# A change to a kernel

A Trainium2 kernel in raw Bass. Each change is traced through the code before it is run; then its result is given, and at the end why.

## The inputs

From the reference program:

~~~python
kernel_name = 'mk_gnn_resnorm_d4_gnn_r32_95d23c'
~~~

The reference program's inputs, by name, type and shape:

~~~text
x: float32 [3125, 128]
src: int32 [100000]
dst: int32 [100000]
L0_gnn_W1: float32 [128, 256]
L0_gnn_b1: float32 [128]
L0_gnn_g1: float32 [128]
L0_gnn_be1: float32 [128]
L0_gnn_W2: float32 [128, 128]
L0_gnn_b2: float32 [128]
L0_gnn_g2: float32 [128]
L0_gnn_be2: float32 [128]
L1_gnn_W_fwd: float32 [128, 128]
L1_gnn_b_fwd: float32 [128]
L1_gnn_W_bwd: float32 [128, 128]
L1_gnn_b_bwd: float32 [128]
L2_gnn_Wi: float32 [128, 128]
L2_gnn_bi: float32 [128]
L2_gnn_A: float32 [128, 128]
L2_gnn_Wp: float32 [128, 130]
L3_gnn_Wq: float32 [128, 128]
L3_gnn_bq: float32 [128]
L3_gnn_Wk: float32 [128, 128]
L3_gnn_bk: float32 [128]
L3_gnn_Wv: float32 [128, 128]
L3_gnn_bv: float32 [128]
L3_gnn_Wo: float32 [128, 128]
L3_gnn_bo: float32 [128]
~~~

## The kernel

This version passes the check below. Parts that the changes do not touch are left out, as marked.

~~~python
import concourse.bass as bass
from concourse import mybir
from contextlib import ExitStack
P = 128
N = 3125
NB = -(-N // P)
NP = NB * P
E = 100000
GE = 512
NG = -(-E // GE)
EP = NG * GE
NT = EP // P
UE = 2 * GE
NU = EP // UE
PE_EDGES = 256
NPAIR = EP // PE_EDGES
WP = 98
WN = 32
NWIN = NP // WN
SUB = NP // 4
HALF = SUB // 2
LAST = E - (NG - 1) * GE
EPS = 1e-5
CENTER = NP // 2
CW = 391
NC = -(-N // CW)
VW = NC * CW
BANK = 512
MAX_GROUPS = ((0, 4, 446, 0), (4, 3, 448, 4 * 446))
SPARE = (2, 6)
assert 4 * 446 + 3 * 448 == VW
CHUNKS = [(c, min(BANK, NP - c)) for c in range(0, NP, BANK)]
H = 8
HD = P // H
QUADS = 2
HQ = H // QUADS
HW = 32
QK_SLOTS = ((0, 0), (0, 1), (1, 0), (1, 1), (0, 2), (2, 0))
KQK = len(QK_SLOTS) * HD
MASKED = -1e30
HALVES = (slice(0, 3 * BANK), slice(3 * BANK, NP))
SC = 5
GNN_LAYERS = 4
NORM = 11.4
EXP_BITS = 0x7F800000
EXP_ONE = 1 << 23
PAIR0 = 512
VISIT0 = 64
RING = 5
PAIRS = 4
OHD = 4
ROWS = 4
def gnn(nc, ins, out):
    f32, bf16, f16, i32 = mybir.dt.float32, mybir.dt.bfloat16, mybir.dt.float16, mybir.dt.int32
    ALU = mybir.AluOpType
    ACT = mybir.ActivationFunctionType
    AX = mybir.AxisListType
    ds = bass.ds
    a_table = nc.dram_tensor("a_table", (NP, 2 * P), f16).ap()
    a_edges = nc.dram_tensor("a_edges", (NG, P, 2 * GE), f16).ap()
    r1_edges = nc.dram_tensor("r1_edges", (P, EP), f32).ap()
    c_parts = nc.dram_tensor("c_parts", (2 * NP, NP), bf16).ap()
    dst_half = nc.dram_tensor("dst_half", (WP, EP // WP), f16).ap()
    c_whole = nc.dram_tensor("c_whole", (NP, NP), f32).ap()
    pair_rows = nc.dram_tensor("pair_rows", (2, WP, NPAIR // WP), i32).ap()
    unit_rows = nc.dram_tensor("unit_rows", (2, WP, NU // WP), i32).ap()
    block_rows = nc.dram_tensor("block_rows", (2, NWIN), i32).ap()
    qk_parts = nc.dram_tensor("qk_parts", (6, P, NP), bf16).ap()
    head_sums = nc.dram_tensor("head_sums", (QUADS, P, NP), f32).ap()
    flag_row = nc.dram_tensor("flag_row", (P, 1), f32).ap()
# ... lines 71 to 76 left out
    with ctx:
        def sem(name):
            return ctx.enter_context(nc.semaphore(name))
        at = [-(-nc.sbuf_base // 64) * 64]
        size = {f32: 4, i32: 4, bf16: 2, f16: 2}
        def sb(name, shape, dt):
            n = size[dt]
            for s in shape[1:]:
                n *= s
            t = nc.alloc_sbuf_tensor_at(name, shape, dt, offset=at[0])
            at[0] += -(-n // 64) * 64
            assert at[0] <= nc.sbuf_usable_end, (name, at[0])
            return t
# ... lines 90 to 94 left out
        W = {n: sb(n, [P, a.shape[1]], f32) for n, a in ins.items() if n[0] == "W"}
        V = {n: sb(n, [P, 1], f32) for n, a in ins.items() if n[0] == "v"}
# ... lines 97 to 142 left out
        def below_top():
            assert at[0] <= top, at[0]
# ... lines 145 to 168 left out
        over = sb("over", [P, NWIN], f32)
# ... lines 170 to 234 left out
        psum = ctx.enter_context(nc.psum_tensor("psum", [P, 8 * BANK], f32))
        def bank(j, n=BANK):
            return psum[:, j * BANK:j * BANK + n]
# ... lines 238 to 253 left out
        S = {n: sem(n) for n in names}
# ... lines 255 to 270 left out
        def after(eng, s, n):
            if not (isinstance(n, int) and n <= 0):
                eng.wait_ge(s, n)
        def hold(name, eng, s, n):
            eng.wait_ge(s, n)
            eng.sem_inc(held[name], 1)
        def unit(eng, g):
            word = eng.value_load(unit_tab[0:1, 3, ds(g, 1)], min_val=0, max_val=(VISIT0 + NB * NU) * 1024)
            def number(value, least, most):
                return nc.s_assert_within(eng.snap(value), least, most)
            return (number(word & 31, 0, NB - 1), number((word >> 5) & 31, 1, NB),
                    number(word >> 10, 0, VISIT0 + NB * NU))
        def window(eng, w, done_pairs):
            word = eng.value_load(block_tab[0:1, 3, ds(w, 1)], min_val=0, max_val=NPAIR * 512 + NPAIR)
            first = nc.s_assert_within(eng.snap(word & 511), 0, NPAIR - 2)
            end = nc.s_assert_within(eng.snap(word >> 9), 2, NPAIR)
            if done_pairs is None:
                before = eng.value_load(block_tab[0:1, 2, ds(w, 1)], min_val=PAIR0 - NPAIR, max_val=PAIR0 + NWIN * NPAIR)
            else:
                before = nc.s_assert_within(eng.snap((done_pairs - first) & 65535), PAIR0 - NPAIR, PAIR0 + NWIN * NPAIR)
            return first, end, before
        def slot_again(n, slots, j, u):
            before = u - slots if u >= slots else max(w for w in range(n) if w % slots == u % slots) - n
            return j * n + (before + 1 + n)
        def step_slot(k):
            return 3 if k == NB - 1 else k % 3
        def steps_before(j, k):
            last = k - 3 if 3 <= k < NB - 1 else (-1 if k == NB - 1 else k - 4)
            return j * (2 * NB) + (2 * (last + 1) + 2 * NB)
        def stepped(name, eng, i):
            steps[name] += 1
            i.then_inc(step[name], 1)
            eng.wait_ge(step[name], steps[name])
        def stage_end(name, eng, last):
            if last is None:
                eng.sem_inc(done[name], 1)
            else:
                last.then_inc(done[name], 1)
        def stage_skip(name, eng):
            eng.sem_inc(done[name], 1)
            passed[name] += 1
        def stage_start(name, eng):
            passed[name] += 1
            for e in done:
                eng.wait_ge(done[e], passed[name])
        roots = dict(act=0, dve=0)
        def root_act(act, to, of, bias):
            n = roots["act"] = roots["act"] + 1
            act.wait_ge(S["root_asked"], n)
            nc.scalar.activation(to, of, ACT.Sqrt, bias=bias).then_inc(S["root_made"], 1)
        def root_dve(dve, to):
            n = roots["dve"] = roots["dve"] + 1
            dve.sem_inc(S["root_asked"], 1)
            dve.wait_ge(S["root_made"], n)
            stepped("dve", dve, nc.vector.reciprocal(to, to))
# ... lines 326 to 342 left out
        def norm_act(act):
            n = norms["act"] = norms["act"] + 1
            act.wait_ge(S["ln_dve"], 3 * n - 1)
            nc.scalar.activation(z[:, :], y[:, :], ACT.Square).then_inc(S["ln_sq"], 1)
            act.wait_ge(S["ln_psum"], 3 * n - 1)
            root_act(act, rstd[:, :], bank(7, NB), eps1[:, 0:1])
        def norm_dve(dve):
            n = norms["dve"] = norms["dve"] + 1
            dve.sem_inc(S["ln_dve"], 1)
            dve.wait_ge(S["ln_psum"], 3 * n - 2)
            nc.vector.tensor_tensor(y[:, :], y[:, :], psum[:, 0:NP], ALU.subtract).then_inc(S["ln_dve"], 1)
            root_dve(dve, rstd[:, :])
            dve.sem_inc(S["ln_dve"], 1)
            dve.wait_ge(S["ln_psum"], 3 * n)
            nc.vector.tensor_tensor(x[:, :], y[:, :], psum[:, 0:NP], ALU.mult).then_inc(done["dve"], 1)
# ... lines 358 to 401 left out
            def load_counts(q, transposed):
                with sp.Fori(0, steps_sp) as i:
                    for r in range(RING):
                        hold("sp", sp, S["c_used"], steps_sp * (RING * q) + i * RING + (r + 1))
                        if transposed:
                            sp.dma_start_transpose(
                                c_ring[:, r, :],
                                c_parts[ds((i // RING) * NP, NP), ds((i % RING) * (RING * P) + r * P, P)]
                            ).then_inc(c_loaded[r], 16)
                        else:
                            sp.dma_start(c_ring[:, r, :], c_parts[ds(i * (RING * P) + r * P, P), :]
                                         ).then_inc(c_loaded[r], 16)
            stage_start("sp", sp)
            def fetch_r1(i):
                for s in range(2):
                    after(sp, h2_psum[4], 2 * i + s - 1)
                    sp.dma_start(r1_in[:, s, :], r1_edges[:, ds((2 * i + s) * UE, UE)]).then_inc(r1_loaded[s], 16)
# ... lines 419 to 441 left out
                def load_masks(i):
                    for r in range(RING):
                        if not isinstance(i, int):
                            hold("sp", sp, S["s_free"],
                                 i * (RING * 2 * HQ) + ((r + 1 - RING) * 2 * HQ + 2 + quad * NB * 2 * HQ))
                        sp.dma_start_transpose(mask[:, r, :], c_parts[0:NP, ds(i * (RING * P) + r * P, P)]
                                               ).then_inc(mask_loaded[r], 16)
# ... lines 449 to 463 left out
                                         "(k p) t -> p k t", p=P)).then_inc(full_loaded[w % 3], 16)
                stage_end("sp", sp, None)
            stage_start("sp", sp)
            for h in range(H):
                quad, row = h // HQ, (h % HQ) * HW
                sp.dma_start(y[h * HD:(h + 1) * HD, 0:VW], head_sums[quad, row:row + HD, 0:VW]).then_inc(S["sums_back"], 16)
                sp.dma_start(z[h:h + 1, 0:VW], head_sums[quad, row + HD:row + HD + 1, 0:VW]).then_inc(S["sums_back"], 16)
            stage_end("sp", sp, None)
            stage_start("sp", sp)
            for b in range(NB):
                rows = min(P, N - b * P)
                sp.wait_ge(S["out_sb"], b + 1)
                sp.dma_start(out[b * P:b * P + rows, :], y[0:rows, b * P:(b + 1) * P]).then_inc(S["out_stored"], 16)
            sp.wait_ge(S["out_stored"], 16 * NB)
        @block.gpsimd
        def _(pool):
            g = nc.gpsimd
            stepped("pool", pool, g.memset(identf[:, :], 0.0))
            stepped("pool", pool, g.memset(identb[:, :], 0.0))
            for m in (identf, identb):
                g.affine_select(out=m[:, :], in_=m[:, :], compare_op=ALU.not_equal, fill=1.0, base=0,
                                pattern=[[-1, P]], channel_multiplier=1)
            pool.wait_ge(loaded, 16 * len(ins))
            for m, sign in ((W["Wp"], 1), (W["WpT"], -1)):
                g.affine_select(out=m[:, :], in_=m[:, :], compare_op=ALU.is_ge, fill=0.0, base=-1,
                                pattern=[[sign, P]], channel_multiplier=-sign)
            g.memset(onesb[:, :], 1.0)
            g.memset(zerosb[:, :], 0.0)
            g.memset(eps1[:, :], EPS)
            g.memset(far[:, :], -MASKED)
            g.iota(nodeid[:, :], pattern=[[P, 1]], base=0, channel_multiplier=1,
                   allow_small_or_imprecise_dtypes=True)
            g.iota(nodec[:, :], pattern=[[P, NB]], base=-CENTER, channel_multiplier=1,
                   allow_small_or_imprecise_dtypes=True)
            g.iota(window_at[:, :], pattern=[[-P, NWIN]], base=0, channel_multiplier=0,
                   allow_small_or_imprecise_dtypes=True)
            g.iota(iota_row[:, :], pattern=[[1, P]], base=0, channel_multiplier=0,
                   allow_small_or_imprecise_dtypes=True)
            g.iota(iota_sub[:, :], pattern=[[1, SUB]], base=0, channel_multiplier=0,
                   allow_small_or_imprecise_dtypes=True)
            g.iota(win[:, 0, :], pattern=[[-1, NPAIR]], base=NPAIR, channel_multiplier=0,
                   allow_small_or_imprecise_dtypes=True)
            g.iota(win[:, 1, :], pattern=[[1, NPAIR]], base=1, channel_multiplier=0,
                   allow_small_or_imprecise_dtypes=True)
            g.iota(iota[:, :], pattern=[[1, NP]], base=-CENTER, channel_multiplier=0,
                   allow_small_or_imprecise_dtypes=True).then_inc(S["consts_ready"], 1)
            stage_end("pool", pool, None)
            stage_start("pool", pool)
            for _ in range(2):
                stage_skip("pool", pool)
            def take_rows(i, s):
                g.tensor_copy(gidx[:, s, :], src_i[:, ds(16 * i + 4 * s, 4)]).then_inc(S["row_sb"], 1)
            def gather(i, more, windows=None):
                for s in range(4):
                    if windows is not None:
                        hold("pool", pool, S["window_done"], windows + s)
                    if s < 3:
                        take_rows(i, s + 1)
                    elif more:
                        take_rows(i + 1, 0)
                    after(pool, gat_free[s], i)
                    hold("pool", pool, S["row_sb"], 4 * i + s + 1)
                    for k in range(4):
                        if k % 2 == 0 and (s or not isinstance(i, int) or i):
                            hold("pool", pool, gathered[(2 * s + k // 2 - 2) % 8], 32 * i + (32 if s else 0))
                        g.indirect_dma_start(gat[:, s, 2 * k * P:2 * (k + 1) * P], None, a_table,
                                             bass.IndirectOffsetOnAxis(ap=gidx[:, s, k:k + 1], axis=0)
                                             ).then_inc(gathered[2 * s + k // 2], 16)
            take_rows(0, 0)
            gather(0, True)
            gather(1, True)
            with pool.Fori(1, 14) as i:
                gather(2 * i, True, 7 * i - 2)
                gather(2 * i + 1, True, 7 * i + 2)
            with pool.Fori(28, NG // 4 - 1) as i:
                gather(i, True)
            gather(NG // 4 - 1, False)
            stage_end("pool", pool, None)
            for n in range(4, 7):
                stage_start("pool", pool)
                if n == 4:
                    pool.wait_ge(S["bn2_ready"], 1)
                    pool.sem_inc(S["agg_added"], VISIT0)
                    def add_sums(i):
                        for s in range(2):
                            first, end, before = unit(pool, 2 * i + s)
                            with pool.Fori(first, end) as b:
                                hold("pool", pool, S["agg_taken"], before + b + 1)
                                hold("pool", pool, S["agg_added"], before + b)
                                g.tensor_tensor(y[:, ds(b * P, P)], y[:, ds(b * P, P)], visit_sum[:, :], ALU.add
                                                ).then_inc(S["agg_added"], 1)
                    with pool.Fori(0, NU // 2) as i:
                        add_sums(i)
                stage_end("pool", pool, None)
            stage_start("pool", pool)
            stepped("pool", pool, g.memset(selh[:, :], 1.0))
            stepped("pool", pool, g.affine_select(out=selh[:, :], in_=selh[:, :], compare_op=ALU.is_ge, fill=0.0,
                                                  base=0, pattern=[[1, P]], channel_multiplier=-HD))
            stepped("pool", pool, g.affine_select(out=selh[:, :], in_=selh[:, :], compare_op=ALU.is_ge, fill=0.0,
                                                  base=HD - 1, pattern=[[-1, P]], channel_multiplier=HD))
            stepped("pool", pool, g.memset(qp[KQK:P, :, :], 1.0))
            stepped("pool", pool, g.memset(vaug[:, :, :, :], 0.0))
            g.memset(vaug[:, :, :, HD:HD + 1], 1.0).then_inc(S["vaug_ready"], 1)
            stage_end("pool", pool, None)
            for quad in range(QUADS):
                stage_start("pool", pool)
                stage_end("pool", pool, None)
                stage_start("pool", pool)
                stage_end("pool", pool, None)
            stage_start("pool", pool)
            stage_end("pool", pool, None)
            stage_start("pool", pool)
        @block.scalar
        def _(act):
            a = nc.scalar
            act.wait_ge(S["prep_ready"], 1)
            a.activation(y[:, :], z[:, :], ACT.Square, accum_out=ab_norms[:, 0:1])
            a.activation(squares[:, :], W["W1"][:, :], ACT.Square, accum_out=ab_norms[:, 1:2]
                         ).then_inc(S["squares_ready"], 1)
            act.wait_ge(S["squares_psum"], 1)
            a.activation(ab_norms[:, :], bank(5, 2), ACT.Sqrt, scale=float(P)).then_inc(S["norms_ready"], 1)
            act.wait_ge(S["prep_ready"], 3)
            for b in range(NB):
                act.wait_ge(S["ab_ready"], b + 1)
                o = (b % 4) * BANK
                a.activation(a_parts[:, b, 0, :], psum[:, o:o + P], ACT.Copy, scale=ab_up[:, 0:1].bitcast(f32))
                a.activation(b_parts[:, 0, b * P:(b + 1) * P], psum[:, o + P:o + 2 * P], ACT.Copy,
                             scale=ab_up[:, 0:1].bitcast(f32)).then_inc(S["ab_high"], 1)
            act.wait_ge(S["ab_high"], NB)
            act.wait_ge(S["weff_ready"], 1)
            a.activation(wtmp[:, 0, :], weff[:, :], ACT.Abs, accum_out=vec[:, 9:10]).then_inc(S["weff_abs"], 1)
            act.wait_ge(S["weff_ready"], 2)
            for k, (of, n) in enumerate(((weff, P), (W["WiT"], P), (V["v_bi"], 1), (W["Wfb"], 2 * P),
                                             (V["v_g2"], 1), (V["v_be2"], 1))):
                after(act, S["squares_ready"], k and k + 1)
                a.activation(squares[:, 0:n], of[:, 0:n], ACT.Square, accum_out=norms4[:, k:k + 1]
                             ).then_inc(S["squares_ready"], 1)
            act.wait_ge(S["squares_psum"], 2)
            a.activation(norms4[:, :], bank(5, 6), ACT.Sqrt, scale=float(P)).then_inc(S["norms_ready"], 1)
            act.wait_ge(S["norms_ready"], 2)
            stage_end("act", act, None)
            stage_start("act", act)
            def evict(i, q):
                w = 4 * i + q
                act.wait_ge(S["window_done"], w + 1)
                after(act, c_stored[q], i * 48)
                after(act, S["deg_used"], w + (1 - ROWS))
                o = 2 * (q % 2) * BANK
                both = psum[:, o:o + 2 * BANK].rearrange("p (h c) -> p h c", h=2)[:, :, 0:HALF]
                a.activation(row_counts[:, ds(w, 1)], psum[:, o + BANK + HALF:o + BANK + HALF + 1], ACT.Copy)
                a.activation(c_hi[:, q, :].rearrange("p (h c) -> p h c", h=2), both, ACT.Copy)
                a.activation(c_sum[:, q, :].rearrange("p (h c) -> p h c", h=2), both, ACT.Copy
                             ).then_inc(S["evicted"], 1)
                hold("act", act, S["evicted"], w + 1)
                act.dma_start(whole_rows[ds(w * P, P), :], c_sum[:, q, :]).then_inc(c_stored[q], 16)
                act.dma_start(count_rows[ds(w * P, P), :], c_hi[:, q, :]).then_inc(c_stored[q], 16)
            def store_low(w, q):
                hold("act", act, S["lo_made"], w + 1)
                act.dma_start(count_rows[ds(w * P + 4 * NP, P), :], c_lo[:, q, :]).then_inc(c_stored[q], 16)
                after(act, S["over_ready"], w)
                a.activation(over_out[:, :], c_lo[:, q, :], ACT.Square, accum_out=over[:, ds(w, 1)]
                             ).then_inc(S["over_ready"], 1)
            def evict_four(i):
                for q in range(4):
                    evict(i, q)
                    if not (isinstance(i, int) and q < 2):
                        store_low(4 * i + (q - 2), (q - 2) % 4)
            evict_four(0)
            with act.Fori(1, NWIN // 4) as i:
                evict_four(i)
            for w in (NWIN - 2, NWIN - 1):
                store_low(w, w % 4)
            act.wait_ge(S["deg_used"], NWIN)
            for half in range(2):
                last = a.activation(degs[:, half * HALF:(half + 1) * HALF], bank(6 + half, HALF)[0:4, :], ACT.Copy)
            last.then_inc(S["degs_taken"], 1)
            act.wait_ge(S["over1_ready"], 1)
            with nc.allow_non_contiguous_dma(reason="a column of 128 numbers"):
                act.dma_start(flag_row, over1[:, :]).then_inc(S["over_back"], 16)
            act.wait_ge(S["over_back"], 16)
            act.dma_start(overrow[:, :], flag_row.rearrange("p o -> o p")).then_inc(S["over_back"], 16)
            for q in range(ROWS):
                act.wait_ge(c_stored[q], 48 * (NWIN // ROWS))
            act.wait_ge(S["degs_taken"], 1)
            stage_end("act", act, None)
            stage_start("act", act)
            steps_act = act.value_load(parts_tab[0:1, 0:1], min_val=RING, max_val=2 * RING)
            def load_rows(i):
                for r in range(RING):
                    if isinstance(i, int):
                        act.wait_ge(S["c_used"], i * RING + r + 1)
                    else:
                        hold("act", act, S["c_used"], i * RING + (r + 1))
                    act.dma_start(c_ring[:, r, :], c_parts[ds(i * (RING * P) + r * P, P), :]).then_inc(c_loaded[r], 16)
            load_rows(0)
            for k, half in enumerate((y, z)):
                act.wait_ge(S["halves_psum"], k + 1)
                a.activation(half[:, :], psum[:, 0:NP], ACT.Copy).then_inc(S["halves_taken"], 1)
            load_rows(1)
            root_act(act, dsr[:, :], dsr[:, :], 0.0)
            root_act(act, q2[:, :], q2[:, :], 0.0)
            root_act(act, dd[:, :], dd[:, :], 0.0)
            with act.Fori(2, steps_act) as i:
                load_rows(i)
            stage_end("act", act, None)
            stage_start("act", act)
            def fetch(j, q, s):
                i = 2 * j + q
                after(act, S["h1_psum"], 2 * i + (s - 3))
                for n in (2 * s, 2 * s + 1):
                    act.wait_ge(a_staged[n], 16 * i + 16)
                act.dma_start(a_in[:, 2 * q + s, :, :, :].rearrange("p (o k) m f -> p o (k m f)", o=2),
                              a_edges[ds(4 * i + 2 * s, 2)].rearrange("o p e -> p o e")
                              ).then_inc(a_loaded[2 * q + s], 16)
                after(act, dst_used[s], i + -1)
                act.dma_start(dst_bc[:, 2 * q + s, :], dst_flat[:, ds((2 * i + s) * UE, UE)].broadcast_to([P, UE])
                              ).then_inc(dst_loaded[2 * q + s], 16)
            for q in range(2):
                for s in range(2):
                    fetch(0, q, s)
            root_act(act, vec[:, 3:4], vec[:, 3:4], eps1[:, 0:1])
            act.wait_ge(S["relu_ready"], 1)
            def relu1(i, s):
                after(act, h2_psum[3], 2 * i + s - 1)
                after(act, r1_stored[s], 16 * i)
                act.wait_ge(S["h1_psum"], 2 * i + s + 1)
                a.activation(r1[:, s, :], psum[:, s * UE:(s + 1) * UE], ACT.Relu, scale=vec[:, 4:5],
                             bias=vec[:, 5:6]).then_inc(S["r1_made"], 1)
            def keep_r1(i, s):
                hold("act", act, S["r1_made"], 2 * i + s + 1)
                act.dma_start(r1_edges[:, ds((2 * i + s) * UE, UE)], r1[:, s, :]).then_inc(r1_stored[s], 16)
            def unit_act(j, q, more):
                for s in range(2):
                    relu1(2 * j + q, s)
                    if more:
                        fetch(j + 1, q, s)
                    keep_r1(2 * j + q, s)
            unit_act(0, 0, True)
            with act.Fori(0, NU // 4 - 1) as j:
                unit_act(j, 1, True)
                unit_act(j + 1, 0, True)
            unit_act(NU // 4 - 1, 1, False)
            unit_act(NU // 4, 0, False)
            for s in range(2):
                act.wait_ge(r1_stored[s], 16 * (NU // 2))
            stage_end("act", act, None)
            stage_start("act", act)
            root_act(act, vec[:, 3:4], vec[:, 3:4], eps1[:, 0:1])
            act.wait_ge(S["map_psum"], 1)
            a.activation(w2s[:, :], bank(6, P), ACT.Copy)
            for k in range(GE // P):
                last = a.activation(row3[:, k * P:(k + 1) * P], bank(7)[0:3, 0:P], ACT.Copy)
            last.then_inc(S["bn2_ready"], 1)
            def relu2(i, s):
                after(act, S["agg_done"], 2 * i + s - 1)
                act.wait_ge(h2_psum[4], 2 * i + s + 1)
                a.activation(u[:, s, :, 0, :], psum[:, s * UE:(s + 1) * UE].rearrange("p (k f) -> p k f", f=P), ACT.Relu
                             ).then_inc(h2_taken[4], 1)
            def take_sums(i, s):
                first, end, before = unit(act, 2 * i + s)
                with act.Fori(first, end) as b:
                    act.wait_ge(S["agg_added"], before + b)
                    act.wait_ge(S["agg_psum"], before + b + OHD)
                    a.activation(visit_sum[:, :], bank(4, P), ACT.Copy).then_inc(S["agg_taken"], 1)
            act.sem_inc(S["agg_taken"], VISIT0)
            relu2(0, 0)
            relu2(0, 1)
            take_sums(0, 0)
            with act.Fori(1, NU // 2) as i:
                relu2(i, 0)
                take_sums(i + -1, 1)
                relu2(i, 1)
                take_sums(i, 0)
            take_sums(NU // 2 - 1, 1)
            norm_act(act)
            stage_end("act", act, None)
            def messages(q, width, scales):
                for b in range(NB):
                    act.wait_ge(S["node_psum"], q * NB + b + 1)
                    for m, (to, factor) in enumerate(scales):
                        o = (b % 4) * BANK + m * P
                        last = a.activation(to[:, b * P:(b + 1) * P], psum[:, o:o + P], ACT.Copy,
                                            scale=nd[:, b, factor:factor + 1])
                    last.then_inc(S["node_taken"], 1)
            stage_start("act", act)
            act.wait_ge(S["map_psum"], 2)
            a.activation(nd[:, :, :].rearrange("p b j -> p (b j)"), bank(7, 3 * NB), ACT.Copy
                         ).then_inc(S["nd_sb"], 1)
            act.wait_ge(S["nd_sb"], 1)
            messages(0, 2 * P, ((hn, 0), (hT, 1)))
            act.wait_ge(S["relu_ready"], 2)
            a.activation(y[:, :], y[:, :], ACT.Relu, bias=vec[:, 8:9]).then_inc(S["gcn_relu"], 1)
            norm_act(act)
            stage_end("act", act, None)
            stage_start("act", act)
            act.wait_ge(S["map_psum"], 3)
            a.activation(hT[:, :], psum[:, 0:NP], ACT.Relu, bias=V["v_bi"][:, 0:1]).then_inc(S["map_taken"], 1)
            for k in range(GNN_LAYERS):
                messages(1 + k, P, ((hn, 2),))
                act.wait_ge(S["map_psum"], k + 4)
                a.activation(y[:, :], psum[:, 0:NP], ACT.Relu).then_inc(S["map_taken"], 1)
                for n, half in enumerate(HALVES):
                    act.wait_ge(S["delta_ready"], 2 * k + n + 1)
                    a.activation(z[:, half], z[:, half], ACT.Tanh).then_inc(S["tanh_ready"], 1)
            norm_act(act)
            stage_end("act", act, None)
            stage_start("act", act)
            act.wait_ge(S["bq_ready"], 1)
            act.wait_ge(S["qk_psum"], 1)
            a.activation(y[:, :], psum[:, 0:NP], ACT.Identity, scale=HD ** -0.5, bias=vec[:, 10:11]
                         ).then_inc(S["qk_scaled"], 1)
            act.wait_ge(S["qk_psum"], 2)
            a.activation(z[:, :], psum[:, 0:NP], ACT.Identity, bias=V["v_bk"][:, 0:1]).then_inc(S["qk_scaled"], 1)
            stage_end("act", act, None)
            for quad in range(QUADS):
                stage_start("act", act)
                rows = slice(quad * HQ * HD, (quad + 1) * HQ * HD)
                for n, (mq, mk) in enumerate(QK_SLOTS):
                    for pack, m in ((qp, mq), (kp, 3 + mk)):
                        act.dma_start(pack[n * HD:(n + 1) * HD, :, :],
                                      qk_parts[m][rows, :].rearrange("(h d) n -> d h n", d=HD)).then_inc(packed, 16)
                with act.Fori(0, NB // RING) as i:
                    for r in range(RING):
                        hold("act", act, mask_loaded[r], 16 * i + 16 + quad * (16 * NB // RING))
                        a.activation(mask[:, r, 0:VW], mask[:, r, 0:VW], ACT.Relu, scale=MASKED, bias=far[:, 0:1]
                                     ).then_inc(S["mask_ready"], 1)
                act.wait_ge(S["m_rows_psum"], quad + 1)
                a.activation(m_rows[:, :], psum[0:HQ * 3, 0:NP], ACT.Copy).then_inc(S["m_rows_ready"], 1)
                stage_end("act", act, None)
                stage_start("act", act)
                pairs = 2 * NB
                if not quad:
                    act.sem_inc(S["ex_ready"], pairs)
                def sums_out(j):
                    act.wait_ge(S["pw_free"], j * pairs + (2 + quad * NC) * pairs)
                    after(act, S["o_stored"], 16 * (j + quad * NC))
                    a.activation(o_sb[:, :], bank(6, CW), ACT.Copy).then_inc(S["o_ready"], 1)
                    hold("act", act, S["o_ready"], j + 1 + quad * NC)
                    act.sem_inc(S["pv_taken"], 1)
                    act.dma_start(head_sums[quad, :, ds(j * CW, CW)], o_sb[:, :]).then_inc(S["o_stored"], 16)
                def exp_round(j):
                    for n in range(pairs):
                        if n == 4 and not (isinstance(j, int) and j == 0):
                            sums_out(j + -1)
                        act.wait_ge(S["sc_psum"], j * pairs + n + 1 + quad * NC * pairs)
                        act.wait_ge(S["pw_ready"], steps_before(j, n // 2) + quad * NC * pairs)
                        o = 2 * (n % 3) * BANK
                        a.activation(ex[:, step_slot(n // 2), (n % 2) * 2 * CW:(n % 2 + 1) * 2 * CW
                                        ].rearrange("p (h t) -> p h t", h=2),
                                     psum[:, o:o + 2 * BANK].rearrange("p (h t) -> p h t", h=2)[:, :, 0:CW],
                                     ACT.Exp).then_inc(S["ex_ready"], 1)
                exp_round(0)
                with act.Fori(1, NC) as j:
                    exp_round(j)
                sums_out(NC - 1)
                act.wait_ge(S["o_stored"], 16 * NC * (quad + 1))
                stage_end("act", act, None)
            stage_start("act", act)
            norm_act(act)
            stage_end("act", act, None)
        @block.vector
        def _(dve):
            v = nc.vector
            def do(i):
                stepped("dve", dve, i)
            def split_col(col):
                do(v.tensor_copy(col_b[:, 0:1], col))
                do(v.tensor_tensor(col_f[:, 4:5], col, col_b[:, 0:1], ALU.subtract))
                do(v.tensor_copy(col_b[:, 1:2], col_f[:, 4:5]))
                do(v.tensor_tensor(col_f[:, 5:6], col_f[:, 4:5], col_b[:, 1:2], ALU.subtract))
                do(v.tensor_copy(col_b[:, 2:3], col_f[:, 5:6]))
                do(v.tensor_copy(col_f[:, 0:3], col_b[:, 0:3]))
            def split(parts, whole, at=slice(0, NP)):
                do(v.tensor_copy(parts[:, 0, at], whole[:, at]))
                do(v.tensor_tensor(whole[:, at], whole[:, at], parts[:, 0, at], ALU.subtract))
                do(v.tensor_copy(parts[:, 1, at], whole[:, at]))
                do(v.tensor_tensor(whole[:, at], whole[:, at], parts[:, 1, at], ALU.subtract))
                do(v.tensor_copy(parts[:, 2, at], whole[:, at]))
            def split_messages(whole, taken):
                for i in range(NB // RING):
                    if taken is not None:
                        dve.wait_ge(S["node_taken"], taken + (i + 1) * RING)
                    at = slice(i * RING * P, (i + 1) * RING * P)
                    do(v.tensor_copy(hp[:, 0, at], whole[:, at]))
                    do(v.tensor_tensor(hp[:, 1, at], whole[:, at], hp[:, 0, at], ALU.subtract))
                    dve.sem_inc(S["h_parts"], 1)
                dve.sem_inc(S["h_parts"], NB // RING)
            do(v.memset(meanf[:, :], 1.0 / P))
            dve.wait_ge(loaded, 16 * len(ins))
            do(v.memset(x[:, N:NP], 0.0))
            do(v.memset(z[:, N:NP], 0.0))
            do(v.tensor_reduce(out=vec[:, 11:12], in_=x[:, 0:N], op=ALU.add, axis=AX.X))
            do(v.tensor_scalar(vec[:, 11:12], vec[:, 11:12], 1.0 / N, None, ALU.mult))
            do(v.tensor_scalar(z[:, 0:N], x[:, 0:N], vec[:, 11:12], None, ALU.subtract))
            dve.sem_inc(S["prep_ready"], 1)
            for k, op in enumerate((ALU.min, ALU.max)):
                do(v.tensor_reduce(out=pair_lim[:, k, :], in_=edge_order[:, :].rearrange("p (g e) -> p g e", e=PE_EDGES),
                                   op=op, axis=AX.X))
                do(v.tensor_single_scalar(pair_lim[:, k, :], pair_lim[:, k, :], 5, op=ALU.arith_shift_right))
                do(v.tensor_reduce(out=unit_lim[:, k, :], in_=pair_lim[:, k, :].rearrange(
                    "p (g e) -> p g e", e=UE // PE_EDGES),
                                   op=op, axis=AX.X))
                do(v.tensor_single_scalar(unit_lim[:, k, :], unit_lim[:, k, :], 2, op=ALU.arith_shift_right))
# ... lines 867 to 907 left out
            def visits(tab, n, start):
                do(v.memset(rowf[:, 0, 0:n], 1.0))
                do(v.tensor_tensor(rowf[:, 1, 0:n], tab[:, 1, :], tab[:, 0, :], ALU.subtract))
                do(v.tensor_tensor_scan(rowf[:, 2, 0:n], rowf[:, 0, 0:n], rowf[:, 1, 0:n], 0.0, ALU.mult, ALU.add))
                do(v.tensor_tensor(rowf[:, 3, 0:n], rowf[:, 2, 0:n], tab[:, 1, :], ALU.subtract))
                do(v.tensor_scalar(tab[:, 2, :], rowf[:, 3, 0:n], float(start), None, ALU.add))
# ... lines 914 to 944 left out
            def one_hots(w, p, before):
                slot = (before + p) & (PAIRS - 1)
                dve.wait_ge(S["slot_free"], before + p + 1)
                for t in range(2):
                    v.tensor_scalar(one_src[:, ds(slot, 1), t, 0:SUB].rearrange("p o n -> p (o n)"), iota_sub[:, :],
                                    src_low[:, ds(p * 2 + t, 1)], None, ALU.is_equal)
                v.scalar_tensor_tensor(one_dst[:, ds(slot, 1), :, :].rearrange("p o t n -> p (o t) n"),
                                       row_c[:, ds(p * 2, 2)].rearrange("p (t o) -> p t o", o=1).broadcast_to([P, 2, P]),
                                       window_at[:, ds(w, 1)],
                                       iota_row[:, :].rearrange("p (o n) -> p o n", o=1).broadcast_to([P, 2, P]),
                                       ALU.add, ALU.is_equal).then_inc(S["one_ready"], 1)
            def low_counts(w, q):
                dve.wait_ge(S["evicted"], w + 1)
                v.tensor_tensor(c_lo[:, q, :], c_sum[:, q, :], c_hi[:, q, :], ALU.subtract).then_inc(S["lo_made"], 1)
            def count_four(i):
                done_pairs = None
                for q in range(4):
                    w = 4 * i + q
                    first, end, before = window(dve, w, done_pairs)
                    done_pairs = before + end
                    one_hots(w, first, before)
                    if not (isinstance(i, int) and q < 2):
                        low_counts(4 * i + (q - 2), (q - 2) % 4)
                    with dve.Fori(first + 1, end) as p:
                        one_hots(w, p, before)
# ... lines 970 to 981 left out
            def batch_norm(gain, shift, bias, to):
                root_dve(dve, vec[:, 3:4])
                do(v.tensor_tensor(vec[:, to:to + 1], vec[:, 3:4], gain, ALU.mult))
                do(v.tensor_tensor(vec[:, 2:3], vec[:, 2:3], bias, ALU.add))
                do(v.tensor_tensor(vec[:, 2:3], bias, vec[:, 2:3], ALU.subtract))
                do(v.tensor_tensor(vec[:, 2:3], vec[:, 2:3], vec[:, to:to + 1], ALU.mult))
                do(v.tensor_tensor(vec[:, to + 1:to + 2], shift, vec[:, 2:3], ALU.add))
            stage_start("dve", dve)
            def weigh(half, degrees, to):
                do(v.tensor_tensor(hT[:, :], half[:, :], degrees[:, :], ALU.mult))
                do(v.tensor_reduce(out=vec[:, to:to + 1], in_=hT[:, :], op=ALU.add, axis=AX.X))
                do(v.tensor_tensor(hT[:, :], hT[:, :], half[:, :], ALU.mult))
                do(v.tensor_reduce(out=vec[:, to + 1:to + 2], in_=hT[:, :], op=ALU.add, axis=AX.X))
# ... lines 995 to 1039 left out
            def count(g, k, s, last=GE):
                dve.wait_ge(h2_psum[3], k + 1)
                for half, n in ((0, GE), (1, last)):
                    i = v.bn_stats(stats[:, ds(2 * g + half, 1), :].rearrange("p o s -> p (o s)"),
                                   bank(4 + 2 * s + half, n))
                i.then_inc(h2_taken[3], 1)
# ... lines 1046 to 1079 left out
            def low_part(i, s):
                dve.wait_ge(h2_taken[4], 2 * i + s + 1)
                v.scalar_tensor_tensor(u[:, s, :, 1, :], psum[:, s * UE:(s + 1) * UE].rearrange("p (k f) -> p k f", f=P),
                                       0.0, u[:, s, :, 0, :], ALU.max, ALU.subtract).then_inc(S["low_ready"], 1)
            def one_hot_rows(i, s):
                g = 2 * i + s
                first, end, before = unit(dve, g)
                low_part(i, s)
                with dve.Fori(first, end) as b:
                    dve.wait_ge(S["agg_psum"], before + b)
                    v.tensor_tensor(ohd[:, ds((before + b) & (OHD - 1), 1), :, :].rearrange("p o k d -> p (o k) d"),
                                    iota[:, ds(b * P, P)].rearrange("p (o d) -> p o d", o=1).broadcast_to([P, UE // P, P]),
                                    dst_h[:, ds(g * (UE // P), UE // P)].rearrange("p (k o) -> p k o", o=1
                                                                                   ).broadcast_to([P, UE // P, P]),
                                    ALU.is_equal).then_inc(S["agg_ready"], 1)
            def pass2(i):
                for s in range(2):
                    one_hot_rows(i, s)
# ... lines 1098 to 1244 left out
            def count_pair(k, p, before, new):
                slot = (before + p) & (PAIRS - 1)
                pe.wait_ge(S["one_ready"], before + p + 1)
                for s in range(2):
                    for half, n in ((0, HALF), (1, HALF + 1)):
                        last = t.matmul(bank(2 * k + half, n), one_dst[:, ds(slot, 1), s, :].rearrange("p o n -> p (o n)"),
                                        one_src[:, ds(slot, 1), s, half * HALF:half * HALF + n
                                                ].rearrange("p o n -> p (o n)"),
                                        start=new and s == 0, stop=True, skip_group_check=True)
                last.then_inc(S["slot_free"], 1)
            def source_degrees(w, q):
                pe.wait_ge(S["lo_made"], w + 1)
                for part in (c_hi, c_lo):
                    for half in range(2):
                        last = t.matmul(bank(6 + half, HALF)[0:4, :], sel4[:, :],
                                        part[:, q, half * HALF:(half + 1) * HALF],
                                        start=False, stop=True, skip_group_check=True)
                last.then_inc(S["deg_used"], 1)
# ... lines 1263 to 1299 left out
            def node_rows(q, features, weights, width, halves=None):
                for b in range(NB):
                    for n, half in enumerate(HALVES):
                        if halves and b * P == half.start:
                            after(pe, halves[0], halves[1] and halves[1] + n - 1)
                    after(pe, S["node_taken"], q * NB + b - 3 if b > 3 else 0)
                    o = (b % 4) * BANK
                    t.matmul(psum[:, o:o + width], features[:, b * P:(b + 1) * P], weights[:, 0:width],
                             start=True, stop=True).then_inc(S["node_psum"], 1)
            def feature_rows(weights, features, ready):
                for c, w in CHUNKS:
                    last = t.matmul(psum[:, c:c + w], weights[:, :], features[:, c:c + w], start=True, stop=True)
                last.then_inc(ready, 1)
# ... lines 1313 to 1357 left out
            def layer2(i, s):
                pe.wait_ge(S["r1_made"], 2 * i + s + 1)
                after(pe, h2_taken[3], 2 * i + s - 1)
                for half in range(2):
                    last = t.matmul(bank(4 + 2 * s + half), W["W2T"][:, :], r1[:, s, half * GE:(half + 1) * GE],
                                    start=True, stop=True)
                last.then_inc(h2_psum[3], 1)
# ... lines 1365 to 1382 left out
            def layer2_rows(i, s):
                pe.wait_ge(r1_loaded[s], 16 * i + 16)
                after(pe, S["low_ready"], 2 * i + s - 1)
                for half in range(2):
                    t.matmul(bank(2 * s + half), onesb[0:3, 0:P], row3[:, :], start=True, stop=True)
                for k in range(UE // P):
                    last = t.matmul(psum[:, s * UE + k * P:s * UE + (k + 1) * P], r1_in[:, s, k * P:(k + 1) * P],
                                    w2s[:, :], start=False, stop=True, skip_group_check=True)
                last.then_inc(h2_psum[4], 1)
# ... lines 1392 to 1485 left out
                def scores(j, n):
                    pe.wait_ge(S["ex_ready"], slot_again(pairs, 3, j, n) + quad * NC * pairs)
                    s0 = (n // 2) * P
                    for e in range(2):
                        hh = (n % 2) * 2 + e
                        last = t.matmul(bank(2 * (n % 3) + e, CW), qp[0:KQK + 3, hh, s0:s0 + P],
                                        kp[0:KQK + 3, hh, ds(j * CW, CW)], start=True, stop=True)
                    last.then_inc(S["sc_psum"], 1)
                def weighted(j, k):
                    if k == 0:
                        hold("pe", pe, S["pv_taken"], j + 1 + quad * NC)
                    pe.wait_ge(S["pw_ready"], j * pairs + 2 * k + 2 + (quad * NC + 1) * pairs)
                    for hh in range(HQ):
                        last = t.matmul(psum[hh * HW:(hh + 1) * HW, 6 * BANK:6 * BANK + CW],
                                        vaug[:, k, quad * HQ + hh, :], pw[:, step_slot(k), hh * CW:(hh + 1) * CW],
                                        start=(k == 0), stop=(k == NB - 1))
                    last.then_inc(S["pw_free"], 2)
                def targets(j, first, final):
                    for k in range(NB):
                        for n in (2 * k + 3, 2 * k + 4):
                            if n < pairs:
                                scores(j, n)
                            elif not final:
                                scores(j + 1, n - pairs)
                        if k:
                            weighted(j, k - 1)
                        elif not first:
                            weighted(j + -1, NB - 1)
# ... lines 1514 to 1534 left out
_INS = ["x", "src", "dst", "L0_gnn_W1", "L0_gnn_b1", "L0_gnn_g1", "L0_gnn_be1", "L0_gnn_W2", "L0_gnn_b2", "L0_gnn_g2",
# ... lines 1536 to 1538 left out
def kernel(**inputs):
# ... lines 1540 to 1544 left out
    def edges(e):
        padded = _np.full((EP,), NP - 1, e.dtype)
        padded[:E] = e
        return padded
# ... lines 1549 to 1578 left out
    for name, array in laid.items():
        array = _np.ascontiguousarray(array)
        arrays[f"in_{name}"] = array
        ins[name] = nc.dram_tensor(f"in_{name}", array.shape, _mybir.dt.from_np(array.dtype), kind="ExternalInput").ap()
    out = nc.dram_tensor("out_x", (N, P), _mybir.dt.float32, kind="ExternalOutput").ap()
# ... lines 1584 to 1587 left out
~~~

## The check

Each version is built for the chip and then run in the instruction-level simulator with its race detector on. The run must end, and the outputs must be finite and agree with the reference within bounds. A version can fail by a data race, a semaphore race, a deadlock, NaN or inf, wrong values, a read of memory that it has not written, or a refusal by the build. The simulator fills memory that was never written with NaN and refuses most reads of bytes that still belong to an earlier tile.

## Change 1, to the kernel above

~~~diff
--- before.py
+++ after.py
@@ -661,9 +661,12 @@
                 a.activation(half[:, :], psum[:, 0:NP], ACT.Copy).then_inc(S["halves_taken"], 1)
             load_rows(1)
             root_act(act, dsr[:, :], dsr[:, :], 0.0)
+            load_rows(2)
             root_act(act, q2[:, :], q2[:, :], 0.0)
+            load_rows(3)
+            load_rows(4)
             root_act(act, dd[:, :], dd[:, :], 0.0)
-            with act.Fori(2, steps_act) as i:
+            with act.Fori(RING, steps_act) as i:
                 load_rows(i)
             stage_end("act", act, None)
             stage_start("act", act)
~~~

### Trace

1. The diff has one hunk, in ACT's third stage. `load_rows(2)` is added between the `dsr` and `q2` roots. `load_rows(3)` and `load_rows(4)` are added between the `q2` and `dd` roots. The loop start moves from 2 to `RING` = 5. Touched: `c_ring` slots 0 to 4, `c_parts` rows, `c_loaded[0..4]`, waits on `S["c_used"]`, and the position of `root_asked`/`root_made`.

2. Rows read: `load_rows(i)` reads `ds(i*640 + r*128, 128)`. Trip 2 covers rows 1280 to 1919, trip 3 covers 1920 to 2559, and trip 4 covers 2560 to 3199. With NP = 3200, trip 4 ends exactly at row NP. `c_parts` has 6400 rows, so trip 9, the last possible, ends at 6399. Everything is in bounds.

3. Trip count: `steps_act` is loaded with `min_val=RING, max_val=2 * RING`, so it lies between 5 and 10. Before, the trips were 0, 1, 2..steps-1. Now they are 0, 1, 2, 3, 4, 5..steps-1. For steps = 10 both give ten loads of five slots. For steps = 5 both should give five. No required load is lost or doubled, provided the loop can run zero times.

4. Slot reuse: for i = 2, r = 0 the old loop waited on `c_used` at 11, and the new integer branch also waits at 11. For i = 4, r = 4 both wait at 25. The DMA and its increment of 16 on `c_loaded[r]` are the same, in the same order per slot. The reuse protection is unchanged.

5. `hold` versus `wait_ge`: integer trips do not perform `eng.sem_inc(held[name], 1)`, so ACT makes 15 fewer such increments. Could something need that total? The printed lines only increment `held`; its setup is left out. The old total already varied with `steps_act`, 15 for five steps and 40 for ten, and `load_rows(1)` uses the plain wait ahead of the same kind of DMA. No printed wait depends on it.

6. Could the earlier loads deadlock with the roots? `root_dve` increments `root_asked` and waits on `root_made`. ACT now answers `q2` only after `c_used` reaches 15, and `dd` only after 25. A cycle would need PE to require a DVE result made after those roots before it consumes chunks 5 to 19. PE's `aggregate` and the DVE body of this stage are left out. The printed `load_rows(1)` already waits for 6 to 10 before the `dsr` root is answered, so PE gets through the first ring with no root answered. That shows nothing about later chunks by itself, but no printed line makes them need `q2` or `dd`.

7. Opposite direction: DVE cannot wait for the whole aggregation before asking for the roots, since in the old order chunks from 10 on were loaded after all three roots. The new order makes DVE wait longer in `root_dve`, while its root operands `dsr`, `q2`, `dd` are still handed over by the same pair of semaphores. The order of the three answers is unchanged, so each ask pairs with its own buffer.

8. Does the empty loop matter? `over` sums the squares of the low count part. Counts that bf16 represents exactly leave it zero, which probably selects steps = 5 for ordinary edges. Padding adds 352 edges at node 3199, and 352 = 1.375 * 256 is exact in bf16. So `Fori(5, 5)` is likely at run time. If the loop tested only at its end, trip 5 would wait on `c_used` from 26 to 30, load unwanted rows and add 16 to each `c_loaded[r]`. Later loads and reads of `c_ring` would then race with it.

9. Evidence on that test: `unit` gives first ≤ NB-1 and end ≥ 1, and `window` gives first ≤ NPAIR-2 and end ≥ 2. `Fori(first + 1, end)` may thus always have a trip, which would fit a loop that must not be empty. PE's `count_four_pe` is left out and could itself need two pairs. The Trainium skill does not say how an empty loop runs. This stays open and rests on the builder.

10. Weighing: addresses, slot waits and increments match the old sequence exactly, and no cycle is visible. The riskiest new access is the `c_ring` write of trips 2 to 4 ahead of the roots, closed by `act.wait_ge(S["c_used"], i * RING + r + 1)`. The main residual risk is the empty `Fori(RING, steps_act)`, then the unseen PE/DVE dependency. With neither shown to fail, the forecast is a pass with moderate confidence.

Verdict before the run: it passes the check (chance of passing: 60 in 100).

### Result

The version failed with a data race.

~~~text
RaceCondition: Single-core race (core 0)
WRITE(dst_bc_155) without proper synchronization with prior op WRITE(c_ring_149) that updates c_loaded3 to 96, but this WRITE only waited on c_loaded3 >= 80. Both are SDMA packets (numbered per (queue, engine) ring, over the whole run, in the order their producers registered them): prior is packets on HWDGE queue of Activation (qActDynamicHW) engines 0,1,2,3,4,5,6,7,8,9,10,11,12,13,14,15 (#330 on engine 0); current is packets on HWDGE queue of Activation (qActDynamicHW) engines 0,1,2,3,4,5,6,7,8,9,10,11,12,13,14,15 (#333 on engine 0): same ring (engine 0), but no packet from #330 up to (not in [cut]
Prior Instruction I-2531 : ACT DMACopy out=[dt.bfloat16@c_ring_149_set+9600:[[16000, 128], [1, 3200]], R64[Activation_bcreg0_lo:Activation_bcreg0_hi]] in=[dt.bfloat16@c_parts_set:R[Activation_tmp_2529][[3200, 128], [1, 3200]], R64[Activation_bcreg0_lo:Activation_bcreg0_hi]] queue=qActDynamicHW mode=Copy oob_is_err=True cce_op=AluOpType.bypass single_packet=False ant_dge_precooked=True  update:S[c_loaded3]+=16
Current Instruction I-2554 : ACT DMACopy out=[dt.float16@dst_bc_155_set:[[4096, 128], [1, 1024]]] in=[dt.float16@dst_half_set:[[0, 128], [1, 1024]]] queue=qActDynamicHW mode=Copy oob_is_err=True cce_op=AluOpType.bypass single_packet=False ant_dge_precooked=True  update:S[dst_loaded0]+=16
~~~

## Trying a fix

Step 8 found this fault. The prior DMA, I-2531, is its surplus trip 5 at r = 3: `c_loaded3` goes from 80 to 96. The `dst_bc` write waited only for 80. Starting at trip 4 guarantees a real trip, since `steps_act` is at least 5.

~~~diff
--- before.py
+++ after.py
@@ -665,7 +665,6 @@
             root_act(act, q2[:, :], q2[:, :], 0.0)
             load_rows(3)
-            load_rows(4)
             root_act(act, dd[:, :], dd[:, :], 0.0)
-            with act.Fori(RING, steps_act) as i:
+            with act.Fori(RING - 1, steps_act) as i:
                 load_rows(i)
             stage_end("act", act, None)
~~~

With five steps, the loop runs only trip 4, so each `c_loaded[r]` ends at 80. With ten steps, it runs trips 4 to 9 and each ends at 160. Trips 2 and 3 still precede `dd`, while trip 4 returns behind it, as in the passing kernel. No wait or address is new. A second fault hidden behind the race remains possible, but the remaining early loads only repeat waits that the failing run already passed. Chance of passing: 91 in 100.

The patched version passed the check.

The pass confirms that the race is gone once the loop starts at trip 4; the patched version was not run on a chip. The patch cures the fault: the surplus load is no longer issued. It gives up one part of the change, trip 4 ahead of the `dd` root, and keeps trips 2 and 3 early. That `steps_act` was 5 is inferred from the message, where the awaited 80 is five loads of slot 3 at 16 each, and ten steps are not shown to have run.

## Why change 1 failed

The failure and the repair together imply the rule: this `Fori` runs its body once even when its start equals its end, as a loop that tests after its body does. The code of `Fori` itself is not printed. The original start of 2 lay below `min_val=RING`, which protected it. A chip would be exposed too: the Trainium skill's page "DMA: Bandwidth & Descriptors" says that writes of two DMAs on one queue are not ordered, so surplus count rows may land over the next stage's data.

The trace in hindsight. Steps 8 and 9 reached the deciding place and left it open; step 10 then forecast a pass. Step 8 expected the race on `c_ring` instead of on the next stage's `dst_bc`. Step 10's "increments match the old sequence exactly" holds only under step 3's proviso "provided the loop can run zero times", which nothing printed supported. At five steps a sixth trip ran, so step 3's "both should give five" did not hold for the changed version.

The printed code pointed the other way. `unit` and `window` assert bounds on their loop ends, such as `number((word >> 5) & 31, 1, NB)` and `snap(word >> 9), 2, NPAIR`, which fit loops that always have a trip but do not prove it.

The cycle that step 6 considered did not occur: the failing run reached the `dst_bc` write of the next stage with `load_rows(2)` ahead of the `q2` root and `load_rows(3)` and `load_rows(4)` ahead of `dd`. The counts in steps 2 and 4 stand. Step 5's "15 fewer such increments" misses the extra trip, whose five `hold` calls make it 10 fewer when `steps_act` is 5. Step 10 also named the wrong access as the riskiest: it was the write of trip 5, not those of trips 2 to 4.

To carry over. When trips are peeled off a loop with a run-time bound, compare the new start with the bound's least value: here an empty `Fori` still ran its body once, and that DMA had no waiter before its bytes were reused.
